# A change to a kernel

A Trainium2 kernel in raw Bass. Each change is traced through the code before it is run; then its result is given, and at the end why.

## The inputs

From the reference program:

~~~python
kernel_name = 'mk_seq_preln_d2_jaxref_r8_0fda52'
~~~

The reference program's inputs, by name, type and shape:

~~~text
L0_attn_x: float32 [2, 1024, 128]
L0_attn_norm_attn_w: float32 [128]
L0_attn_Wq: float32 [128, 128]
L0_attn_Wk: float32 [128, 32]
L0_attn_Wv: float32 [128, 32]
L0_attn_Wo: float32 [128, 128]
L0_attn_qn_w: float32 [8]
L0_attn_kn_w: float32 [8]
L0_attn_ssm_norm_w: float32 [128]
L0_attn_Wx: float32 [128, 320]
L0_attn_Wdt: float32 [64, 128]
L0_attn_bdt: float32 [128]
L0_attn_A_log: float32 [128, 128]
L0_attn_Dp: float32 [128]
L0_attn_Wsel: float32 [128, 128]
L0_attn_bsel: float32 [128]
L0_attn_sel_gate: float32 [128]
L0_attn_Wimp: float32 [128, 128]
L0_attn_bimp: float32 [128]
L0_attn_Wg: float32 [128, 128]
L0_attn_bg: float32 [128]
L0_attn_Wout: float32 [128, 128]
L0_attn_norm_ffn_w: float32 [128]
L0_attn_W1: float32 [128, 1024]
L0_attn_W2: float32 [512, 128]
L0_ffn_scores: float32 [512, 8]
L0_ffn_expert_weights: float32 [512, 2]
L0_ffn_expert_indices: int32 [512, 2]
L0_ffn_w1: float32 [8, 128, 512]
L0_ffn_w2: float32 [8, 512, 128]
L0_ffn_bias: float32 [128]
L1_attn_W_dq: float32 [32, 128]
L1_attn_W_uq: float32 [128, 32]
L1_attn_W_dkv: float32 [32, 128]
L1_attn_W_uk: float32 [128, 32]
L1_attn_W_uv: float32 [128, 32]
L1_attn_W_o: float32 [128, 128]
L1_ffn_w_r1: float32 [128, 32]
L1_ffn_b_r1: float32 [32]
L1_ffn_w_r2: float32 [32, 8]
L1_ffn_b_r2: float32 [8]
L1_ffn_w_h1: float32 [128, 32]
L1_ffn_b_h1: float32 [32]
L1_ffn_w_h2: float32 [32, 1]
L1_ffn_b_h2: float32 [1]
L1_ffn_expert_w1: float32 [8, 256, 64]
L1_ffn_expert_b1: float32 [8, 64]
L1_ffn_expert_w2: float32 [8, 64, 384]
L1_ffn_expert_b2: float32 [8, 384]
L1_ffn_w_s1: float32 [256, 64]
L1_ffn_b_s1: float32 [64]
L1_ffn_w_s2: float32 [64, 384]
L1_ffn_b_s2: float32 [384]
L1_ffn_shared_weight: float32 []
L1_ffn_w_f1: float32 [128, 256]
L1_ffn_b_f1: float32 [256]
L1_ffn_w_f2: float32 [256, 128]
L1_ffn_b_f2: float32 [128]
L1_ffn_integration_weight: float32 [128]
L1_ffn_mu: float32 [128]
~~~

## The kernel

This version passes the check below. Parts that the changes do not touch are left out, as marked.

~~~python
import numpy as np
import concourse.bass as bass
from concourse import mybir
from contextlib import ExitStack, contextmanager
F32 = mybir.dt.float32
BF16 = mybir.dt.bfloat16
I32 = mybir.dt.int32
ALU = mybir.AluOpType
ACT = mybir.ActivationFunctionType
AX = mybir.AxisListType
D = 128
BATCH, SEQ = 2, 1024
T = BATCH * SEQ
BLK = 512
# ... lines 15 to 44 left out
        self.nc, self.ctx = nc, ctx
# ... lines 46 to 54 left out
    def sb(self, name, shape, dt=F32, ctx=None):
        return (ctx or self.ctx).enter_context(self.nc.sbuf_tensor(name, shape, dt))
    def sem(self, name):
        s = self.sem_ctx.enter_context(self.nc.semaphore(name))
        self.sems.append(s)
        return s
# ... lines 61 to 63 left out
        ctx = ExitStack()
# ... lines 65 to 73 left out
        for ctx, _ in self.stale:
# ... lines 75 to 80 left out
    def m(self, name, rows=128, lo=0, n=None):
        o = MOFF[name] + lo
        return self.mats[0:rows, o:o + (MATS[name] - lo if n is None else n)]
    def m_at(self, name, rows, cols=None):
# ... lines 85 to 87 left out
    def c(self, name, rows=128):
# ... lines 89 to 103 left out
def normalise(k, tag, src, ncols, outs, groups=1, eps=1e-5, centre=None):
# ... lines 105 to 107 left out
    with ExitStack() as ctx:
# ... lines 109 to 127 left out
        with nc.Block() as block:
            @block.tensor
            def _(pe):
# ... lines 131 to 141 left out
                for b in range(nb):
# ... lines 143 to 146 left out
                    for j in range(per):
                        jt = b * per + j
                        if groups == 1:
                            lhs = r[:, jt:jt + 1].to_broadcast([128, 128])
                        else:
                            lhs = rx[:, jt * groups:(jt + 1) * groups, :].rearrange("p g d -> p (g d)")
                        last = nc.tensor.matmul(k.bank[4 + b % 2][:, sl(j, TILE)], lhs, k.m("ident"),
                                                start=True, stop=True)
                    last.then_inc(spread, 1)
            @block.scalar
            def _(act):
                for b in range(nb):
                    if centre is not None:
                        act.wait_ge(src_ready, b + 1)
                    nc.scalar.activation(sq[:, sl(b)], src[:, sl(b)], ACT.Square).then_inc(squared, 1)
                act.wait_ge(var_ready, 1)
                nc.scalar.activation(sd[:, :], ve[:, :], ACT.Sqrt).then_inc(sd_ready, 1)
            @block.vector
            def _(dve):
                link = linker(dve, own)
                if centre is not None:
                    for b in range(nb):
                        dve.wait_ge(centred, b + 1)
                        nc.vector.tensor_copy(src[:, sl(b)], k.bank[b][:, :]).then_inc(src_ready, 1)
                dve.wait_ge(stat_done, 1)
                nc.vector.tensor_scalar_add(ve[:, :], stat, eps).then_inc(var_ready, 1)
                dve.wait_ge(sd_ready, 1)
                link(nc.vector.reciprocal(r[:, :], sd[:, :]))
                link(nc.vector.tensor_tensor(t[:, :], r[:, :], r[:, :], ALU.mult))
                link(nc.vector.tensor_tensor(t[:, :], t[:, :], ve[:, :], ALU.mult))
                link(nc.vector.tensor_scalar(t[:, :], t[:, :], -0.5, 1.5, ALU.mult, ALU.add))
                if groups == 1:
                    nc.vector.tensor_tensor(r[:, :], r[:, :], t[:, :], ALU.mult).then_inc(r_ready, 1)
                else:
                    wide = [128, width, HD]
                    nc.vector.tensor_tensor(rx[:, :, :], r[:, :].unsqueeze(2).to_broadcast(wide),
                                            t[:, :].unsqueeze(2).to_broadcast(wide), ALU.mult).then_inc(r_ready, 1)
                if centre is not None:
                    dve.wait_ge(src_ready, nb)
                for b in range(nb):
                    dve.wait_ge(spread, b + 1)
                    for out, w in outs:
                        nc.vector.scalar_tensor_tensor(out[:, sl(b)], src[:, sl(b)], 1.0 if w is None else w,
                                                       k.bank[4 + b % 2][:, :], ALU.mult, ALU.mult)\
                            .then_inc(scaled, 1)
Q_ORDER = [0, 0, 0, 1, 1, 1, 2, 2, 2]
K_ORDER = [0, 1, 2] * 3
def attention(k, tag, q_lin, k_lin, k_heads, v, causal, attn_t, front, units, tok=None, residual=False):
    nc = k.nc
    scale = float(HD) ** -0.5
# ... lines 197 to 203 stand in the diff
    CONSTS = 3 if causal else 1
    RING = 3
    with ExitStack() as ctx:
        qa = [k.sb(f"{tag}_qa{i}", [128, 4, SEQ], BF16, ctx) for i in range(RING)]
        ka = [k.sb(f"{tag}_ka{i}", [128, nk, SEQ], BF16, ctx) for i in range(RING)]
        qu = [k.sb(f"{tag}_qu{i}", [128, 4, SEQ], BF16, ctx) for i in range(2)]
        ku = [k.sb(f"{tag}_ku{i}", [128, nk, BLK], BF16, ctx) for i in range(2)]
        probs = [k.sb(f"{tag}_probs{i}", [128, 2, BLK], F32, ctx) for i in range(4)]
        mx = k.sb(f"{tag}_mx", [128, QT, 4], F32, ctx)
        mneg = k.sb(f"{tag}_mneg", [128, QT, 4], F32, ctx)
        mres = k.sb(f"{tag}_mres", [128, QT, 4], F32, ctx)
        mparts = k.sb(f"{tag}_mparts", [128, QT, 3, 4], BF16, ctx)
        mrow = k.sb(f"{tag}_mrow", [12, 2, BLK], BF16, ctx)
        osb = k.sb(f"{tag}_osb", [128, BLK], F32, ctx)
        rden = k.sb(f"{tag}_rden", [128, 4, 4], F32, ctx)
        if tok is None:
# ... lines 220 to 225 stand in the diff
        scores_exp = [k.bank[4], k.bank[5]]
        out_acc = k.bank[6]
        turned = k.bank[7]
        max_units = []
        for qt in range(QT):
            for j in range(4):
                max_units.append((qt, j, SEQ if not causal else (qt + 1) * TILE))
        exp_units = []
        for qb in range(2):
            for kt in range(QT if not causal else 4 * (qb + 1)):
                c0 = max(0, kt * TILE - qb * BLK) if causal else 0
                for hp in range(2):
                    exp_units.append((qb, kt, hp, c0))
        NM, NE = len(max_units), len(exp_units)
        half_end = [max(s for s, u in enumerate(exp_units) if u[0] == qb) for qb in range(2)]
        MID = half_end[0] + 1
        DUE = MID - 6 if not causal else MID - 5
        cost = [n + 70 for _, _, n in max_units]
        own_from = min(n for n in range(NM + 1) if sum(cost[n:]) * NE <= sum(cost) * (DUE + 1))
        stream = [(0, n) for n in range(own_from, NM)] + [(1, n) for n in range(own_from)]
        places, done, spent = [], 0, 0
        for place in range(2 * NE):
            upto = done
            while upto < NM and spent + cost[stream[upto][1]] / 2 <= sum(cost) * (place + 1) / (2 * NE):
                spent += cost[stream[upto][1]]
                upto += 1
            places.append(stream[done:upto])
            done = upto
        assert done == NM
        first_half = sum(1 for u in max_units if u[0] < QT // 2)
        assert own_from >= first_half
        def slot_of(unit):
            return next(p for p in range(2 * NE) if unit in places[p]) // 2
        done_half = [slot_of((1, first_half - 1)), slot_of((0, NM - 1))]
# ... lines 260 to 267 stand in the diff
        mturned = [k.sem(f"{tag}_mturned{h}") for h in range(2)]
        mrow_ready = [k.sem(f"{tag}_mrow_ready{h}") for h in range(2)]
        mrow_sent = [k.sem(f"{tag}_mrow_sent{h}") for h in range(2)]
        exp_scored = k.sem(f"{tag}_exp_scored")
        probs_ready = k.sem(f"{tag}_probs_ready")
        pv_done = k.sem(f"{tag}_pv_done")
        osb_ready = k.sem(f"{tag}_osb_ready")
        oturned = k.sem(f"{tag}_oturned")
        normed = k.sem(f"{tag}_normed")
        own_dve = k.sem(f"{tag}_own_dve")
        own_norm = k.sem(f"{tag}_own_norm")
        final_turned = k.sem(f"{tag}_final_turned")
        final_copied = k.sem(f"{tag}_final_copied")
        vst = [k.sb(f"{tag}_vst{i}", [128, QT, nk, 32], F32, ctx) for i in range(2)]
        vst_cleared = k.sem(f"{tag}_vst_cleared")
        vstaged = k.sem(f"{tag}_vstaged")
        first_of = [min(i for i, u in enumerate(units) if u[1] == b) for b in range(2)]
        front.borrow(probs, qa, ka, ident_b, const_ready)
        def load_k(eng, i, j):
            g, b = units[i]
            heads = slice(g, g + 1) if shared else slice(4 * g, 4 * g + 4)
            eng.dma_start(ka[i % RING][HD * j:HD * j + HD, :, :], k_lin[K_ORDER[j], :, heads, sl(b, SEQ)])\
                .then_inc(loaded[i % 2], 16)
        with nc.Block() as block:
            @block.sync
            def _(sp):
                def load_part(i, p):
                    g, b = units[i]
# ... lines 296 to 303 stand in the diff
                        if K_ORDER[j] == p:
                            load_k(sp, i, j)
                        if Q_ORDER[j] == p:
                            sp.dma_start(qa[i % RING][HD * j:HD * j + HD, :, :],
                                         q_lin[Q_ORDER[j], :, 4 * g:4 * g + 4, sl(b, SEQ)]).then_inc(loaded[i % 2], 16)
                def load(i):
                    for p in range(3):
                        load_part(i, p)
                def rows(i, half):
                    sp.wait_ge(mrow_ready[half], i + 1)
                    for p in range(3):
                        sp.dma_start(qa[i % RING][MROW + p:MROW + p + 1, :, sl(half)],
                                     mrow[4 * p:4 * p + 4, half, :]).then_inc(mrow_sent[half], 16)
                def mirror(i):
                    sp.wait_ge(loaded[i % 2], 18 * 16 * (i // 2 + 1))
                    if i >= 2:
                        sp.wait_ge(max_taken, NM * (i - 1))
                    sp.dma_start(qu[i % 2][64:128, :, :], qa[i % RING][0:64, :, :]).then_inc(mirrored, 16)
# ... lines 322 to 352 stand in the diff
                    nc.gpsimd.tensor_copy(mask_kq[:, :], k.m("mask_kq")).then_inc(const_ready, 1)
                    nc.gpsimd.tensor_copy(mask_qk[:, :], k.m("mask_qk")).then_inc(const_ready, 1)
                pool.wait_ge(const_ready, CONSTS)
                for i in range(2):
                    nc.gpsimd.memset(vst[i][:, :, :, :], 0.0).then_inc(vst_cleared, 1)
# ... lines 358 to 368 stand in the diff
                    return 0 if shared else j
                def max_unit(i, n):
                    qt, j, w = max_units[n]
                    if n == 0:
                        pe.wait_ge(mirrored, 32 * (i + 1))
                    pe.wait_ge(max_taken, NM * i + max(n - 1, 0))
                    out = scores_max[n % 2]
                    for lo in range(0, w, BLK):
                        hi = min(lo + BLK, w)
                        diag = causal and hi == w
                        if lo == 0:
                            lhs, rhs = qa[i % RING][0:64, j, sl(qt, TILE)], ka[i % RING][0:64, kj(j), 0:hi]
                        else:
                            lhs, rhs = qu[i % 2][64:128, j, sl(qt, TILE)], ku[i % 2][64:128, kj(j), 0:hi - BLK]
                        ins = nc.tensor.matmul(out[:, lo:hi], lhs, rhs, start=True, stop=not diag)
                        if diag:
                            ins = nc.tensor.matmul(out[:, w - TILE:w], ident_b[:, :], mask_qk[:, :], start=False,
                                                   stop=True)
                    ins.then_inc(max_scored, 1)
                def turn_max(i, half):
                    pe.wait_ge(mparts_ready[half], i + 1)
                    if i > 0:
                        pe.wait_ge(normed, 2 * i - 1 + half)
                    for t in range(4):
                        last = nc.tensor.matmul(turned[0:12, sl(t, TILE)],
                                                mparts[:, 4 * half + t, :, :].rearrange("p a j -> p (a j)"),
                                                ident_b[:, :], start=True, stop=True)
                    last.then_inc(mturned[half], 1)
                def exp_unit(i, s):
# ... lines 398 to 403 stand in the diff
                        if i > 0 or s > 0:
                            pe.wait_ge(probs_ready, 2 * (NE * i + s) + jj - 1)
                        j = 2 * hp + jj
                        out = scores_exp[jj]
                        diag = causal and kt // 4 == qb
                        ins = nc.tensor.matmul(out[:, c0:BLK], ka[i % RING][0:KROWS, kj(j), sl(kt, TILE)],
                                               qa[i % RING][0:KROWS, j, qb * BLK + c0:(qb + 1) * BLK], start=True,
                                               stop=not diag)
                        if diag:
                            ins = nc.tensor.matmul(out[:, c0:c0 + TILE], ident_b[:, :], mask_kq[:, :],
                                                   start=False, stop=True)
                        ins.then_inc(exp_scored, 1)
                def pv_quad(i, kt_slot, vstage, part):
                    qb, kt, _, c0 = exp_units[kt_slot]
                    if part == 0:
                        pe.wait_ge(probs_ready, 2 * (NE * i + kt_slot + 2))
                        if kt_slot == 0:
                            pe.wait_ge(vstaged, i + 1)
                        if kt_slot == 0 or kt_slot == MID:
                            pe.wait_ge(osb_ready, 2 * i + qb)
                    mid = (c0 + BLK) // 2
                    cols = slice(c0, mid) if part == 0 else slice(mid, BLK)
                    for j in range(4):
                        last = nc.tensor.matmul(out_acc[32 * j:32 * j + 32, cols], vstage[:, kt, kj(j), :],
                                                probs[(kt_slot + j // 2) % 4][:, j % 2, cols],
                                                start=kt == 0 and part == 0,
                                                stop=kt_slot + 1 == half_end[qb], skip_group_check=True)
                    if part == 1:
                        last.then_inc(pv_done, 2)
                def turn_out(i, qb):
                    pe.wait_ge(osb_ready, 2 * i + qb + 1)
                    pe.wait_ge(normed, 2 * i + qb)
                    if qb == 0:
                        pe.wait_ge(mrow_ready[1], i + 1)
                    elif i + 1 < UNITS:
                        pe.wait_ge(mrow_ready[0], i + 2)
                    for t in range(4):
                        last = nc.tensor.matmul(turned[:, sl(t, TILE)], osb[:, sl(t, TILE)], k.m("ident"),
                                                start=True, stop=True)
                    last.then_inc(oturned, 1)
                def first_pass(i, place):
                    for ahead, n in places[place]:
                        if i + ahead < UNITS:
                            max_unit(i + ahead, n)
                def body(i):
                    for s in range(NE):
                        odd = s % 2 == 1
                        if odd and s > 1:
                            products_with_v = (i, s - 3, vst[i % 2])
# ... lines 453 to 462 left out
                        if s == done_half[0] + 2 and i + 1 < UNITS:
# ... lines 464 to 471 left out
                front.tensor_first(pe)
                pe.wait_ge(const_ready, CONSTS)
                for n in range(own_from):
                    max_unit(0, n)
                    front.tensor_second(pe, n)
                    if n == first_half + 1:
                        turn_max(0, 0)
                for i in range(UNITS):
                    body(i)
                for part in range(2):
                    pv_quad(UNITS - 1, NE - 2, vst[1], part)
                turn_out(UNITS - 1, 1)
# ... lines 484 to 492 left out
            def _(act):
                def rows(i, half):
                    act.wait_ge(mturned[half], i + 1)
                    if i > 0:
                        act.wait_ge(mrow_sent[half], 48 * i)
                    nc.scalar.copy(mrow[:, half, :], turned[0:12, :]).then_inc(mrow_ready[half], 1)
# ... lines 499 to 502 left out
                def body(i):
                    for s in range(NE):
# ... lines 505 to 515 left out
                        if s == 3 and i + 1 < UNITS:
# ... lines 517 to 519 left out
                        if s == done_half[0] + 2 and i + 1 < UNITS:
                            rows(i + 1, 0)
                def stage(i):
# ... lines 523 to 527 left out
                    if i == first_of[b]:
                        front.v_wait(act, b)
                    heads = slice(g, g + 1) if shared else slice(4 * g, 4 * g + 4)
                    nc.scalar.copy(vst[i % 2][:, :, :, 0:HD], v[:, b * QT:(b + 1) * QT, heads, :]).then_inc(vstaged, 1)
                front.scalar_first(act)
                front.scalar_second(act)
                stage(0)
                rows(0, 0)
                front.scalar_third(act)
                for i in range(UNITS):
                    body(i)
                out_copy(UNITS - 1, 1)
# ... lines 540 to 543 left out
            def _(dve):
# ... lines 545 to 566 left out
                def out_norm(i, qb):
# ... lines 568 to 574 left out
                    nc.vector.tensor_tensor(dst, tv[:, :, :, 0:8],
                                            rden[:, :, :].unsqueeze(3).to_broadcast([128, 4, 4, 8]), ALU.mult)\
                        .then_inc(normed, 1)
                def body(i):
                    for s in range(NE):
                        for ahead, n in places[2 * s] + places[2 * s + 1]:
                            if i + ahead < UNITS:
# ... lines 582 to 584 left out
                            if (ahead, n) == (1, first_half - 1) and i + 1 < UNITS:
# ... lines 586 to 590 left out
                front.vector_first(dve)
                for n in range(own_from):
                    take_max(0, n)
                    front.vector_second(dve, n)
                    if n == first_half - 1:
                        combine(0, 0)
                for i in range(UNITS):
                    body(i)
                out_norm(UNITS - 1, 1)
# ... lines 600 to 630 left out
def one(lhs, rhs, rows=slice(0, 128), cols=slice(0, BLK)):
    return [(rows, cols, lhs, rhs, True, True)]
class HybridFront:
    Q_BANK = [0, 2, 1, 3]
    ROT_BANK = [1, 3, 6, 0]
    def __init__(self, k, d, ctx, x_in, consts_in, rest_in, hc, rall, v, work):
# ... lines 637 to 645 left out
        self.tq = k.sb("rope_q", [128, 2, SEQ], ctx=ctx)
# ... lines 647 to 665 left out
        self.hc_dve = k.sem("front_hc_dve")
        self.hc_act = k.sem("front_hc_act")
        self.sqc_ready = k.sem("front_sqc_ready")
        self.stat_c_done = k.sem("front_stat_c_done")
        self.q_made = k.sem("front_q_made")
        self.sqq_ready = k.sem("front_sqq_ready")
        self.k_made = k.sem("front_k_made")
        self.sqk_ready = k.sem("front_sqk_ready")
        self.rot_made = k.sem("front_rot_made")
        self.kr_made = k.sem("front_kr_made")
        self.s_made = k.sem("front_s_made")
        self.y0_ready = k.sem("front_y0_ready")
        self.rall_ready = k.sem("front_rall_ready")
        self.cos_done = k.sem("front_cos_done")
        self.sin_done = k.sem("front_sin_done")
        self.roped = k.sem("front_roped")
        self.spread_made = k.sem("front_spread_made")
        self.unit_ready = k.sem("front_unit_ready")
        self.rest_first = k.sem("front_rest_first")
        self.rest_second = k.sem("front_rest_second")
        self.own_act = k.sem("front_own_act")
        self.own_dve = k.sem("front_own_dve")
        self.v_made = k.sem("front_v_made")
        self.rs_made = k.sem("front_rs_made")
        self.rs_copied = k.sem("front_rs_copied")
        self.v_taken = k.sem("front_v_taken")
        self.part_ready = [[k.sem(f"front_part_ready{h}{p}") for p in range(3)] for h in range(2)]
        self.sent = [[k.sem(f"front_sent{h}{p}") for p in range(3)] for h in range(2)]
    def send(self, sp, h, p):
        sp.wait_ge(self.part_ready[h][p], 2)
        sp.dma_start(self.d["q_lin"][p][:, sl(h, SEQ)], self.qparts[p][:, sl(h, SEQ)]).then_inc(self.sent[h][p], 16)
        sp.wait_ge(self.part_ready[h][p], 3)
        lin = self.d["k_lin"][p, 0:32, sl(h, SEQ)].rearrange("c (n t) -> n c t", n=2)
        sp.dma_start(lin, self.kparts[p][sl(h, 64), :]).then_inc(self.sent[h][p], 16)
    def sync_first(self, sp, load_part):
        k, first = self.k, MOFF["eye96"]
        sp.dma_start(self.tq[:, :, :], self.d["rope_q"]).then_inc(self.tables_in, 16)
        sp.dma_start(self.tk[:, :, :], self.d["rope_k"]).then_inc(self.tables_in, 16)
        sp.dma_start(k.mats[:, first:], self.d["mats"][:, first:]).then_inc(self.rest_in, 16)
        self.send(sp, 0, 0)
        self.send(sp, 0, 1)
        load_part(0, 0)
        self.send(sp, 0, 2)
        load_part(0, 1)
        load_part(0, 2)
    def sync_second(self, sp):
        for p in range(3):
            self.send(sp, 1, p)
# ... lines 714 to 720 stand in the diff
    def v_wait(self, act, b):
        act.wait_ge(self.v_taken, 4)
    def scalar_third(self, act):
        pass
    def gpsimd_second(self, pool):
        nc = self.k.nc
        kr = slice(64, 128)
        for b in (2, 3):
            pool.wait_ge(self.unit_ready, b + 2)
            pool.wait_ge(self.part_ready[1][0], b - 1)
            nc.gpsimd.tensor_tensor(self.q_rest[b], self.q_main[b], self.qparts[0][:, sl(b)], ALU.subtract)\
                .then_inc(self.rest_second, 1)
        pool.wait_ge(self.unit_ready, 6)
        pool.wait_ge(self.part_ready[1][0], 3)
        pool.wait_ge(self.rest_second, 2)
        nc.gpsimd.tensor_tensor(self.k_rest[kr, :], self.k_main[kr, :], self.kparts[0][kr, :], ALU.subtract)\
            .then_inc(self.rest_second, 1)
        for b in (2, 3):
            pool.wait_ge(self.rest_second, 3)
            pool.wait_ge(self.part_ready[1][1], b - 1)
            nc.gpsimd.tensor_tensor(self.qparts[2][:, sl(b)], self.q_rest[b], self.qparts[1][:, sl(b)], ALU.subtract)\
                .then_inc(self.part_ready[1][2], 1)
        pool.wait_ge(self.part_ready[1][2], 2)
        pool.wait_ge(self.part_ready[1][1], 3)
        nc.gpsimd.tensor_tensor(self.kparts[2][kr, :], self.k_rest[kr, :], self.kparts[1][kr, :], ALU.subtract)\
            .then_inc(self.part_ready[1][2], 1)
    def tensor_first(self, pe):
        k, nc = self.k, self.k.nc
        bank, wc = k.bank, self.wc
        def c(b, n):
            pe.wait_ge(self.x_in[b // 2], 16)
            nc.tensor.matmul(bank[n][:, :], k.m("center"), k.x[:, sl(b)], start=True, stop=True)\
                .then_inc(self.c_made, 1)
        def q(b):
            pe.wait_ge(self.x_in[b // 2], 16)
            nc.tensor.matmul(bank[self.Q_BANK[b]][:, :], wc[:, 0:128], k.x[:, sl(b)], start=True, stop=True)\
                .then_inc(self.q_made, 1)
        def rot(b):
            nc.tensor.matmul(bank[self.ROT_BANK[b]][:, :], self.wr[:, 0:128], k.x[:, sl(b)], start=True, stop=True)\
                .then_inc(self.rot_made, 1)
        def narrow(n, h, weights, sem):
            for b in (2 * h, 2 * h + 1):
                last = nc.tensor.matmul(bank[n][sl(b, 32), :], weights, k.x[:, sl(b)], start=True, stop=True)
            last.then_inc(sem, 1)
        def stat_c(n, h):
            pe.wait_ge(self.sqc_ready, 2 * h + 2)
            for b in (2 * h, 2 * h + 1):
                last = nc.tensor.matmul(bank[n][sl(b, 32), :], k.m("stat_c"), self.sqc[b % 2][:, :], start=True,
# ... lines 769 to 958 left out
        rows = slice(0, 64)
# ... lines 960 to 1003 left out
    def vector_second(self, dve, n):
        k, nc = self.k, self.k.nc
        if n == 10:
            dve.wait_ge(self.v_made, 1)
            dve.wait_ge(self.rs_copied, 1)
            for j in range(4):
                nc.vector.tensor_tensor(self.v[:, :, :, :].rearrange("p (b j) g d -> p j b g d", j=4)[:, j],
                                        k.bank[6].rearrange("p (b j g d) -> p j b g d", b=NBLK, j=4, g=KV)[:, j],
                                        self.rs_tok[:, sl(j, 4)].unsqueeze(2).unsqueeze(3)
                                        .to_broadcast([128, NBLK, KV, HD]), ALU.mult)\
# ... lines 1014 to 1016 left out
def hybrid_attention(k, d, x_in, consts_in, rest_in, hc, rall, attn_t):
    with ExitStack() as ctx:
# ... lines 1019 to 1021 left out
        front = HybridFront(k, d, ctx, x_in, consts_in, rest_in, hc, rall, v, work)
        attention(k, "attn0", by_head(d["q_lin"]), by_head(d["k_lin"][:, 0:32]), KV, v, False, attn_t, front,
# ... lines 1024 to 1037 left out
def prepare_scan(k, d, ctx, hc, rall, bt, ct, b_turned, x_turned, xparts, sel, onehot, a_neg):
# ... lines 1039 to 1051 left out
    ones_set = k.sem("prep_ones")
# ... lines 1053 to 1073 left out
    sent = k.sem("prep_sent")
# ... lines 1075 to 1088 left out
    with nc.Block() as block:
        @block.tensor
        def _(pe):
            def product(what, b):
# ... lines 1093 to 1100 left out
                elif what == "z":
                    pe.wait_ge(dr_ready, b + 1)
                    pe.wait_ge(ones_set, 1)
# ... lines 1104 to 1115 left out
                elif what == "r1":
                    rows = sl(b, 32)
                    ins = nc.tensor.matmul(out[:, :], k.m_at("spread_1", rows).to_broadcast([32, 128]), rall[rows, :],
# ... lines 1119 to 1128 left out
            for b in range(NB):
                rows = sl(b, 32)
                nc.tensor.matmul(k.bank[4 + b][:, :], k.m_at("spread_s", rows).to_broadcast([32, 128]), rall[rows, :],
# ... lines 1132 to 1230 left out
        def _(pool):
            nc.gpsimd.memset(dr[R_DT:R_DT + 1, :], 1.0).then_inc(ones_set, 1)
            pool.wait_ge(ones_set, 1)
# ... lines 1234 to 1249 left out
        def _(sp):
            for h in range(2):
                sp.wait_ge(delta_ready, 2 * h + 2)
                sp.dma_start(d["dt_rows"][:, sl(h, SEQ)], delta[:, sl(h, SEQ)]).then_inc(sent, 16)
            for p, ready in enumerate((high_ready, middle_ready, low_ready)):
                sp.wait_ge(ready, NB)
                for g in range(4):
                    sp.dma_start(xparts[32 * p:32 * p + 32, g, :], parts[p][32 * g:32 * g + 32, :]).then_inc(sent, 16)
            sp.wait_ge(sent, 16 * 14)
    k.free_stale()
def scan_states(k, ctx, bt, ct, a_neg, dt_rows, xparts, b_turned, x_turned, sel, onehot, ssm_in):
# ... lines 1261 to 1266 left out
    dt = [k.sb(f"dt{i}", [128, SEQ], ctx=ctx) for i in range(4)]
    da = [k.sb(f"da{i}", [128, SEQ], ctx=ctx) for i in range(4)]
    st = [k.sb(f"st{i}", [128, SEQ], ctx=ctx) for i in range(4)]
    hc = [k.sb(f"hc{i}", [128, SEQ], ctx=ctx) for i in range(8)]
# ... lines 1271 to 1293 left out
    UNITS = 16
    STEPS = D // UNITS
# ... lines 1296 to 1305 left out
    with nc.Block() as block:
        @block.sync
        def _(sp):
            def load(b, jj, n):
                row = dt_rows[bass.ds(32 * (n % 4) + 4 * jj + n // 4, 1), b * SEQ:(b + 1) * SEQ]
                u = UNITS * step_of(b, jj) + n
                after(sp, decay_ready, u - 3, u, 4)
                sp.dma_start(dt[n % 4][:, :], row.to_broadcast([128, SEQ])).then_inc(dt_arrived[n % 4], 16)
            for b in range(2):
                for n in range(UNITS):
                    load(b, 0, n)
                with sp.Fori(1, STEPS) as jj:
                    for n in range(UNITS):
                        load(b, jj, n)
        @block.tensor
        def _(pe):
            def fill(b, jj, n):
                s = step_of(b, jj)
                u = UNITS * s + n
# ... lines 1325 to 1341 left out
                w = sel[:, bass.ds(4 * jj + n // 4, 1)].to_broadcast([96, 128])
                for h in range(2):
                    cols = slice(b * SEQ + h * BLK, b * SEQ + (h + 1) * BLK)
                    last = nc.tensor.matmul(pair[:, h, :], w, xparts[:, n % 4, cols], start=True, stop=True)
                last.then_inc(dtx_spread, 1)
            def reduce(b, jj, jp, h):
                s = step_of(b, jj)
                if h == 0:
                    pe.wait_ge(col_ready, 4 * s + jp + 1)
                    pe.wait_ge(hc_ready, UNITS * s + 4 * jp + 4)
# ... lines 1352 to 1357 left out
            def open_sums():
                for h in range(2):
                    nc.tensor.matmul(y_bank[h][:, :], zero[:, :], zero[:, 0:1].to_broadcast([128, BLK]), start=True,
                                     stop=False, skip_group_check=True)
            def close_sums():
                for h in range(2):
                    last = nc.tensor.matmul(y_bank[h][:, :], zero[:, :], zero[:, 0:1].to_broadcast([128, BLK]),
                                            start=False, stop=True, skip_group_check=True)
                last.then_inc(y_done, 1)
            def step(b, jj, last):
                first = isinstance(jj, int) and jj == 0
                for n in range(UNITS):
# ... lines 1370 to 1382 left out
                    if n + AHEAD < UNITS:
                        fill(b, jj, n + AHEAD)
                    elif not last:
                        fill(b, jj + 1, n + AHEAD - UNITS)
                    elif b == 0:
                        fill(1, 0, n + AHEAD - UNITS)
# ... lines 1389 to 1401 left out
        def _(act):
            nc.scalar.activation(k.warm[:, :], k.m("ident")[0:1, 0:1], ACT.Exp)
            def columns(b, jj):
                s = step_of(b, jj)
                after(act, decay_ready, UNITS * s, s, 1)
# ... lines 1407 to 1413 left out
            def decay(b, jj, n):
                jp, g = n // 4, n % 4
                s = step_of(b, jj)
                u = UNITS * s + n
# ... lines 1418 to 1428 left out
            def step(b, jj):
                columns(b, jj)
                for n in range(UNITS):
# ... lines 1432 to 1439 left out
        def _(dve):
            nc.vector.memset(zero[:, :], 0.0).then_inc(zeroed, 1)
            def unit(b, jj, n):
                s = step_of(b, jj)
                u = UNITS * s + n
                pair = k.pair[PAIR[n]]
                if n in SPREAD:
                    made = spread_index(b, jj, n) + 1
                    dve.wait_ge(dtx_spread, made)
                    b_rows = bt[:, b * SEQ:(b + 1) * SEQ].rearrange("p (h t) -> p h t", h=2)
# ... lines 1450 to 1460 left out
            def take_sums(b):
                dve.wait_ge(y_done, b + 1)
                for h in range(2):
                    cols = slice(b * SEQ + h * BLK, b * SEQ + (h + 1) * BLK)
# ... lines 1465 to 1467 left out
            for b in range(2):
                for n in range(UNITS):
# ... lines 1470 to 1472 left out
                with dve.Fori(1, STEPS) as jj:
                    for n in range(UNITS):
# ... lines 1475 to 1477 left out
        def _(pool):
            def unit(b, jj, n):
                s = step_of(b, jj)
                u = UNITS * s + n
# ... lines 1482 to 1486 left out
                if n == POOLED - 6:
                    pool.wait_ge(now_copied, 2 * s + 2)
                    after(pool, pool_turned, s, s, 1)
                    one_channel = x_now[:, :, POOLED % 4, POOLED // 4:POOLED // 4 + 1].to_broadcast([128, 8, 128])
# ... lines 1491 to 1493 left out
                nc.gpsimd.tensor_tensor(hc[n % 8][:, :], st[n % 4][:, :], ct[:, b * SEQ:(b + 1) * SEQ], ALU.mult)\
                    .then_inc(hc_ready, 1)
            for b in range(2):
                for n in range(UNITS):
                    unit(b, 0, n)
                with pool.Fori(1, STEPS) as jj:
                    for n in range(UNITS):
                        unit(b, jj, n)
class MiddleFront:
    GLU_ORDER = [0, 2, 3, 1]
    CHUNKS = FF0 // 128
    def __init__(self, k, d, ctx, attn_t, ssm_in, v):
# ... lines 1506 to 1517 left out
        self.rows = k.sb("moe_rows", [3 * EXPERTS, MOE_T], BF16, ctx)
# ... lines 1519 to 1567 left out
        self.sent = [[k.sem(f"mid_sent{h}{p}") for p in range(3)] for h in range(2)]
    def borrow(self, probs, qa, ka, ident_b, const_ready):
# ... lines 1570 to 1577 left out
        self.gy0, self.gya, self.norms = (self.attn_t[:, sl(b)] for b in (0, 2, 3))
        self.evac = [self.w1[:, i, :] for i in range(4)]
        self.halves = []
        for slot in (2, 1):
            pieces = [t[slot].rearrange("p h t -> p (h t)")[:, sl(i, SEQ)] for t in (qa, ka) for i in range(4)]
            self.halves.append((pieces[0:3], pieces[4:7]))
        self.ident_b, self.const_ready = ident_b, const_ready
    def part(self, which, p, b):
        return self.halves[b // 2][which][p][:, sl(b % 2)]
    def send(self, sp, h, p):
        sp.wait_ge(self.part_ready[h][p], 4)
        for which, lin in enumerate((self.d["q_lin"], self.d["k_lin"])):
            sp.dma_start(lin[p][:, sl(h, SEQ)], self.halves[h][which][p]).then_inc(self.sent[h][p], 16)
    def sync_first(self, sp, load_part):
        d = self.d
        sp.dma_start(self.idx_i[:, :, :], d["moe_idx"]).then_inc(self.small_in, 16)
        sp.dma_start(self.wgt[:, :, :], d["moe_wgt"]).then_inc(self.small_in, 16)
        sp.dma_start(self.w1[:, :, :], d["moe_w1"]).then_inc(self.moe_in, 16)
        sp.dma_start(self.w2[:, :, :, :], d["moe_w2"]).then_inc(self.moe_in, 16)
        for p in range(3):
            self.send(sp, 1, p)
        for p in range(3):
            load_part(0, p)
    def sync_second(self, sp):
        for p in range(3):
            self.send(sp, 0, p)
    def gpsimd_first(self, pool):
        k, nc = self.k, self.k.nc
        self.k.clear_stale(pool)
        done = 0
        for b in blocks(T):
            if b:
                nc.gpsimd.tensor_scalar_add(k.x[:, sl(b)], k.x[:, sl(b)], k.c("moe_bias")).then_inc(self.based, 1)
                pool.wait_ge(self.based, b)
            pool.wait_ge(self.x1_ready, b + 1)
            nc.gpsimd.tensor_tensor(k.x[:, sl(b)], k.x[:, sl(b)], k.hn[:, sl(b)], ALU.add).then_inc(self.base_ready, 1)
    def gpsimd_second(self, pool):
        nc = self.k.nc
        steps = [(b, which) for b in (1, 0) for which in range(2)]
        for n, (b, which) in enumerate(steps):
            pool.wait_ge(self.evac_ready, n + 1)
            pool.wait_ge(self.part_ready[0][0], n + 1)
            nc.gpsimd.tensor_tensor(self.evac[n], self.evac[n], self.part(which, 0, b), ALU.subtract)\
                .then_inc(self.rest_pool, 1)
            if n:
                self.low(pool, n - 1, *steps[n - 1])
        self.low(pool, 3, *steps[3])
    def low(self, pool, n, b, which):
        pool.wait_ge(self.rest_pool, n + 1)
# ... lines 1627 to 1635 stand in the diff
    def group_stats(self, n, members):
        nc, k = self.k.nc, self.k
        for i, slot in enumerate(members):
            last = nc.tensor.matmul(k.bank[n][sl(i, 32), :], k.m("mean128").to_broadcast([128, 32]), self.csq[slot],
                                    start=True, stop=True, skip_group_check=True)
        last.then_inc(self.group_made, 1)
    def group_spread(self, pe, i, n):
        nc, k = self.k.nc, self.k
        rows = sl(i, 32)
        nc.tensor.matmul(k.bank[n][:, :], k.m_at("spread_f", rows).to_broadcast([32, 128]), self.norms[rows, :],
                         start=True, stop=True).then_inc(self.spread_made, 1)
    def project(self, pe, b, nq, nk, nv):
        nc, k = self.k.nc, self.k
        x = k.hn[:, sl(b)]
        nc.tensor.matmul(k.bank[nq][:, :], self.fold[:, 0:128], x, start=True, stop=True).then_inc(self.proj_made, 1)
        nc.tensor.matmul(k.bank[nk][:, :], self.wkv[:, 0:128], x, start=True, stop=True).then_inc(self.proj_made, 1)
        for j in range(4):
            last = nc.tensor.matmul(k.bank[nv][:, sl(j, TILE)], k.hn[:, sl(4 * b + j, TILE)], self.wkv[:, 128:256],
                                    start=True, stop=True)
        last.then_inc(self.proj_made, 1)
    def tensor_first(self, pe):
        k, nc = self.k, self.k.nc
        bank, order, NC = k.bank, self.GLU_ORDER, self.CHUNKS
        def merge(b):
            nc.tensor.matmul(bank[b][:, :], k.m("Wo"), self.attn_t[:, sl(b)], start=True, stop=False)
            nc.tensor.matmul(bank[b][:, :], k.m("Wout"), self.ssm_in[:, sl(b)], start=False, stop=True)\
                .then_inc(self.merged, 1)
        def stat(b):
            pe.wait_ge(self.squared, b + 1)
            nc.tensor.matmul(bank[4 + b][:, :], k.m("mean128").to_broadcast([128, 128]), self.sq[b % 2], start=True,
                             stop=True).then_inc(self.stat_made, 1)
        merge(0)
        merge(1)
        stat(0)
        merge(2)
        stat(1)
        merge(3)
        stat(2)
        stat(3)
        def up(n):
            b, c = order[n // NC], n % NC
            if c == 0:
                pe.wait_ge(self.xf_ready, b + 1)
            if n == 0:
                pe.wait_ge(self.x1_ready, NBLK)
            if n >= 2:
                pe.wait_ge(self.glu_ready, n - 1)
            xf = self.attn_t[:, sl(b)]
            nc.tensor.matmul(bank[n % 2][:, :], k.m("W1", lo=c * 128, n=128), xf, start=True, stop=True)
# ... lines 1685 to 1747 left out
        def weights(e):
# ... lines 1749 to 1754 left out
            nc.tensor.matmul(bank[4 + e % 2][:, :], self.pick[:, e:e + 1].to_broadcast([3 * EXPERTS, 128]),
# ... lines 1756 to 1817 left out
    def scalar_first(self, act):
# ... lines 1819 to 1832 left out
        def centred_square(i, n, slot):
# ... lines 1834 to 1836 left out
            nc.scalar.activation(self.csq[slot], bank[n][:, :], ACT.Square).then_inc(self.csq_ready, 1)
# ... lines 1838 to 1907 left out
        for which in range(2):
# ... lines 1909 to 1913 left out
        for which in range(2):
# ... lines 1915 to 1919 left out
    def vector_first(self, dve):
# ... lines 1921 to 1936 left out
        def token_weights():
            nt = MOE_T // TILE
            shape = [128, nt, EXPERTS]
            iota = k.m("iota8").unsqueeze(1).to_broadcast(shape)
            dve.wait_ge(self.small_in, 32)
            link(nc.vector.tensor_copy(self.idx[:, :, :], self.idx_i[:, :, :]))
            for c in range(2):
                link(nc.vector.tensor_tensor(self.tmp[:, :, c, :], self.idx[:, :, c:c + 1].to_broadcast(shape), iota,
                                             ALU.is_equal))
                link(nc.vector.tensor_tensor(self.tmp[:, :, c, :], self.tmp[:, :, c, :],
                                             self.wgt[:, :, c:c + 1].to_broadcast(shape), ALU.mult))
# ... lines 1948 to 1967 left out
        def keep(i, n, slot):
            dve.wait_ge(self.csq_ready, i + 1)
            nc.vector.tensor_copy(self.c_kept[slot], bank[n][:, :]).then_inc(self.c_copied, 1)
# ... lines 1971 to 1977 left out
        def normed(i, n, out, slot, sem):
            dve.wait_ge(self.spread_made, i + 1)
            dve.wait_ge(self.c_copied, 3 if i < 3 else 5)
            nc.vector.tensor_tensor(out, self.c_kept[slot], bank[n][:, :], ALU.mult).then_inc(sem, 1)
# ... lines 1982 to 2052 left out
def latent_layer(k, d, attn_t, ssm_in):
    with ExitStack() as ctx:
        v = k.sb("v1", [128, NT, HEADS, HD], ctx=ctx)
        front = MiddleFront(k, d, ctx, attn_t, ssm_in, v)
        attention(k, "attn1", by_head(d["q_lin"]), by_head(d["k_lin"]), HEADS, v, True, attn_t, front,
# ... lines 2058 to 2118 left out
def route(k, ctx, masks, mixw, picks, shared_w):
# ... lines 2120 to 2136 left out
    b_r2 = k.m("b_r2").unsqueeze(1).to_broadcast([128, NT, EXPERTS])
# ... lines 2138 to 2143 left out
    with nc.Block() as block:
        @block.vector
        def _(dve):
            link = linker(dve, own)
            shape = [128, NT, EXPERTS]
            iota = k.m("iota8").unsqueeze(1).to_broadcast(shape)
            for c in range(2):
                link(nc.vector.tensor_reduce(best[:, :, c], lg[:, :, :], AX.X, ALU.max))
                link(nc.vector.tensor_tensor(t8[:, :, :], lg[:, :, :], best[:, :, c:c + 1].to_broadcast(shape),
# ... lines 2153 to 2155 left out
                if c == 0:
                    link(nc.vector.tensor_tensor(t8[:, :, :], idx[:, :, 0:1].to_broadcast(shape), iota, ALU.is_equal))
# ... lines 2158 to 2160 left out
            for c in range(2):
                for copy in range(3):
                    nc.vector.tensor_tensor(tok[:, :, c, sl(copy, EXPERTS)], idx[:, :, c:c + 1].to_broadcast(shape),
                                            iota, ALU.is_equal)
            nc.vector.tensor_copy(sel[:, :, :], k.m("ident", PICK_ROWS, n=EXPERTS).unsqueeze(2)
                                  .to_broadcast([PICK_ROWS, EXPERTS, EH]))
            link(nc.vector.tensor_reduce(weight_rows[:, :], k.m("ident", PICK_ROWS, lo=3 * EXPERTS, n=3), AX.X,
                                         ALU.add))
            nc.vector.tensor_copy(sel_w[:, :], weight_rows[:, :].to_broadcast([PICK_ROWS, 128]))
# ... lines 2170 to 2214 left out
def refine(k, ctx, xi, masks, mixw, picks, shared_w, w2, b2w, half_b, hb2, arrived, y):
# ... lines 2216 to 2275 left out
    with nc.Block() as block:
        @block.tensor
        def _(pe):
# ... lines 2279 to 2326 left out
            def halt_third(u):
                pe.wait_ge(halt_hid, 3 * u + 2)
                nc.tensor.matmul(k.bank[7][:, :], k.m("w_h2", 32).to_broadcast([32, 128]), hh[:, :], start=True,
# ... lines 2330 to 2540 left out
def build_program(nc, d, y):
    with ExitStack() as ctx:
        k = Core(nc, ctx)
        scratch = {}
        for name, rows in (("q", HEADS), ("k", HEADS)):
# ... lines 2546 to 2552 left out
        with nc.Block() as block:
# ... lines 2554 to 2558 left out
            def _(sp):
                for h in range(2):
                    sp.dma_start(k.x[:, sl(h, SEQ)], d["x"][:, sl(h, SEQ)]).then_inc(x_in[h], 16)
# ... lines 2562 to 2579 left out
def constants():
# ... lines 2581 to 2601 left out
    ang = np.arange(SEQ, dtype=np.float32)[None] * inv_freq.astype(np.float32)[i % 4][:, None]
# ... lines 2603 to 2605 left out
def lay_out(inp):
# ... lines 2607 to 2641 left out
    put("one", np.ones(128, np.float32))
# ... lines 2643 to 2664 left out
def kernel(**inputs):
# ... lines 2666 to 2676 left out
    return r.results[0]["out_y"].T.reshape(BATCH, SEQ, D).copy()
~~~

## The check

Each version is built for the chip and then run in the instruction-level simulator with its race detector on. The run must end, and the outputs must be finite and agree with the reference within bounds. A version can fail by a data race, a semaphore race, a deadlock, NaN or inf, wrong values, a read of memory that it has not written, or a refusal by the build. The simulator fills memory that was never written with NaN and refuses most reads of bytes that still belong to an earlier tile.

## Change 1, to the kernel above

~~~diff
--- before.py
+++ after.py
@@ -197,7 +197,7 @@
     shared = k_heads == GROUPS
     nk = 1 if shared else 4
     ROWS = 9 * HD
-    MROW = 96
+    MROW = ROWS
     KROWS = MROW + 3
     QT = SEQ // TILE
     UNITS = 2 * GROUPS
@@ -220,6 +220,7 @@
             tok = k.sb(f"{tag}_tok", [128, T], F32, ctx)
         attn_tok = tok[:, :].rearrange("p (t m) -> p t m", m=HEADS * HD)
         ident_b = k.sb(f"{tag}_identb", [128, 128], BF16, ctx)
+        ones = k.sb(f"{tag}_ones", [3, SEQ], BF16, ctx)
         mask_kq = k.sb(f"{tag}_maskkq", [128, 128], BF16, ctx)
         mask_qk = k.sb(f"{tag}_maskqk", [128, 128], BF16, ctx)
         scores_max = [p.rearrange("p h t -> p (h t)") for p in k.pair[0:2]]
@@ -260,8 +261,8 @@
         loaded = [k.sem(f"{tag}_loaded{i}") for i in range(2)]
         mirrored = k.sem(f"{tag}_mirrored")
         const_ready = k.sem(f"{tag}_const")
-        q_cleared = [k.sem(f"{tag}_q_cleared{i}") for i in range(RING)]
-        k_cleared = [k.sem(f"{tag}_k_cleared{i}") for i in range(RING)]
+        ones_set = k.sem(f"{tag}_ones_set")
+        ones_in = [k.sem(f"{tag}_ones_in{i}") for i in range(RING)]
         max_scored = k.sem(f"{tag}_max_scored")
         max_taken = k.sem(f"{tag}_max_taken")
         mparts_ready = [k.sem(f"{tag}_mparts_ready{h}") for h in range(2)]
@@ -296,8 +297,10 @@
                     if i == first_of[b]:
                         sp.wait_ge(front.sent[b][p], 32)
                     if i < RING and p == 0:
-                        sp.wait_ge(q_cleared[i], 1)
-                        sp.wait_ge(k_cleared[i], 2)
+                        front.before_ring(sp, i)
+                        sp.wait_ge(ones_set, 1)
+                        sp.dma_start(ka[i][MROW:KROWS, :, :], ones[:, :].unsqueeze(1).to_broadcast([3, nk, SEQ]))\
+                            .then_inc(ones_in[i], 16)
                     elif p == 0:
                         sp.wait_ge(exp_scored, 2 * NE * (i - RING + 1))
                     for j in range(9):
@@ -322,31 +325,28 @@
                     sp.dma_start(ku[i % 2][64:128, :, :], ka[i % RING][0:64, :, BLK:SEQ]).then_inc(mirrored, 16)
                 front.sync_first(sp, load_part)
                 mirror(0)
-                rows(0, 0)
                 if first_of[1 - units[0][1]] == 1:
+                    rows(0, 0)
                     front.sync_second(sp)
                     load(1)
+                    mirror(1)
                 else:
                     load(1)
+                    mirror(1)
+                    rows(0, 0)
                     front.sync_second(sp)
                 for i in range(UNITS):
-                    if i + 1 < UNITS:
+                    if 0 < i < UNITS - 1:
                         mirror(i + 1)
+                    rows(i, 1)
                     if i + 2 < UNITS:
                         load(i + 2)
-                    rows(i, 1)
                     if i + 1 < UNITS:
                         rows(i + 1, 0)
             @block.gpsimd
             def _(pool):
-                def clear(i):
-                    nc.gpsimd.memset(ka[i][64:MROW, :, :], 0.0).then_inc(k_cleared[i], 1)
-                    pool.wait_ge(k_cleared[i], 1)
-                    nc.gpsimd.memset(ka[i][MROW:KROWS, :, :], 1.0).then_inc(k_cleared[i], 1)
-                    pool.wait_ge(k_cleared[i], 2)
-                    nc.gpsimd.memset(qa[i][64:KROWS, :, :], 0.0).then_inc(q_cleared[i], 1)
-                    pool.wait_ge(q_cleared[i], 1)
-                clear(0)
+                nc.gpsimd.memset(ones[:, :], 1.0).then_inc(ones_set, 1)
+                pool.wait_ge(ones_set, 1)
                 front.gpsimd_first(pool)
                 nc.gpsimd.tensor_copy(ident_b[:, :], k.m("ident")).then_inc(const_ready, 1)
                 if causal:
@@ -358,11 +358,7 @@
                     pool.wait_ge(vst_cleared, 2 * i + 1)
                     nc.gpsimd.memset(vst[i][:, :, :, HD:HD + 1], 1.0).then_inc(vst_cleared, 1)
                     pool.wait_ge(vst_cleared, 2 * i + 2)
-                front.before_ring(pool, 1)
-                clear(1)
                 front.gpsimd_second(pool)
-                front.before_ring(pool, 2)
-                clear(2)
             @block.tensor
             def _(pe):
                 def kj(j):
@@ -398,6 +394,8 @@
                     qb, kt, hp, c0 = exp_units[s]
                     if s == 0:
                         pe.wait_ge(mrow_sent[0], 48 * (i + 1))
+                        if i < RING:
+                            pe.wait_ge(ones_in[i], 16)
                     if s == MID:
                         pe.wait_ge(mrow_sent[1], 48 * (i + 1))
                     for jj in range(2):
@@ -714,7 +712,7 @@
         sp.wait_ge(self.rest_in, 16)
     def gpsimd_first(self, pool):
         pool.wait_ge(self.consts_in, 32)
-    def before_ring(self, pool, slot):
+    def before_ring(self, sp, slot):
         pass
     def borrow(self, probs, qa, ka, ident_b, const_ready):
         pass
@@ -1627,9 +1625,9 @@
         pool.wait_ge(self.part_ready[0][1], n + 1)
         self.k.nc.gpsimd.tensor_tensor(self.part(which, 2, b), self.evac[n], self.part(which, 1, b), ALU.subtract)\
             .then_inc(self.part_ready[0][2], 1)
-    def before_ring(self, pool, slot):
-        for p in range(3):
-            pool.wait_ge(self.sent[2 - slot][p], 32)
+    def before_ring(self, sp, slot):
+        for p in range(3 if slot else 0):
+            sp.wait_ge(self.sent[2 - slot][p], 32)
     def centre(self, pe, n, b):
         nc, k = self.k.nc, self.k
         nc.tensor.matmul(k.bank[n][:, :], k.m("center"), k.x[:, sl(b)], start=True, stop=True).then_inc(self.c_made, 1)
~~~

### Trace

1. The diff in order:
- `MROW` goes from 96 to `ROWS` = 9*HD. With HD = 8 (`tv[:, :, :, 0:8]`) it is 72, and `KROWS` goes from 99 to 75.
- A new SBUF tile `ones` [3, 1024] BF16.
- Semaphores `q_cleared` and `k_cleared` (six) go; `ones_set` and `ones_in` (four) come.
- `load_part` calls `front.before_ring(sp, i)`, waits `ones_set`, and sends a DMA into `ka[i][72:75]`.
- SP order: `mirror(1)` moves in front of the loop. In the else branch `rows(0, 0)` moves behind `load(1)` and `mirror(1)`. In the loop `rows(i, 1)` moves in front of `load(i + 2)`.
- Pool: `clear` goes for all three slots, and the memset of `ones` is added.
- PE: `exp_unit` at s == 0 waits `ones_in[i]` for i < 3.
- `before_ring` moves to SP in both fronts. The middle front gives slot 0 no wait.

2. Rows of the score product. Is every row of `ka[i % RING][0:KROWS, ...]` and `qa[...]` written? The loads j = 0..8 write rows 0..71. K rows 72..74 come from the ones DMA, Q rows 72..74 from `qa[i % RING][MROW + p:MROW + p + 1, :, sl(half)]`. The former zero rows 72..95 are no longer read. Half 0 is read from s = 0 behind `mrow_sent[0] >= 48*(i+1)`, half 1 from `MID` behind `mrow_sent[1]`. The matmul starts at partition 0 with 75 rows on both operands, so no later-row start arises. Closed.

3. The ones source. `ones` is memset by Pool with `.then_inc(ones_set, 1)`; SP waits `ones_set >= 1` before the DMA. The source view is [3, nk, 1024] with a repeated middle dimension, the destination [3, nk, 1024] names each element once, and both are BF16. A source may repeat, by the Trainium skill's DMA page. SP issuing a same-dtype copy is legal. Each `ones_in[i]` gets one DMA, 16, and PE waits the full 16. For i >= 3 the rows are still ones, because later loads touch rows 0..71 only. Closed.

4. Ring slots borrowed by the middle front. `for slot in (2, 1)` makes halves[0] live in slot 2 and halves[1] in slot 1. `self.sent[2 - slot][p]` gives sent[1] for slot 1 and sent[0] for slot 2, each awaited at 32 for p = 0..2 before the first write. `sent[0][2]` follows `part_ready[0][2] >= 4`, which follows the four `low` operations and hence their reads. The waits stand at p == 0 on the same SP sequencer that later issues p = 1 and 2. Closed. Space grows by 2 KiB per partition for `ones`; the total cannot be formed from the printed lines. Semaphores fall by two.

5. Loop order. For i = 0: `rows(0,1)`, `load(2)`, `rows(1,0)`. Could `rows(0,1)` need `load(2)`? It needs unit 0's second-half maxima, which stand in `places` with ahead 0 and take their Q and K rows from slot 0 and `mirror(0)`, so not `load(2)`. For i = 1: `mirror(2)` waits loaded[0] >= 576, met by load(2), and max_taken >= NM, met by unit 0. Then `rows(1,1)`, then `load(3)` waits exp_scored >= 2*NE, which is body 0. The last trip, i = UNITS-1, does only `rows(i,1)`. Mirrors are 0, 1 before the loop and 2..UNITS-1 inside it, each once. No cycle appears.

6. Overwrites by the reordered work. `rows(i,1)` writes slot i % 3, last used by unit i-3, and `load(i)` had waited for exp_scored of that unit. `rows(i+1,0)` writes the slot of unit i-2, which is also behind those waits. Closed.

7. The count on `mirrored`. Each mirror does two DMAs, each `.then_inc(mirrored, 16)`. PE waits `mirrored >= 32 * (i + 1)` at n == 0, so 32 for unit 0. Can anything other than mirror(0) supply the 32?
Before the change mirror(1) stood in the loop, after `rows(0, 0)`. That waits `mrow_ready[0] >= 1`, which needs `mturned[0]`, then `mparts_ready[0]`, then maxima of unit 0, then PE past its wait for 32. The old order was therefore tied down.
In the new first branch `rows(0, 0)` still precedes `mirror(1)`. Closed there.
In the new else branch SP runs `mirror(0)`, `load(1)`, `mirror(1)`, `rows(0, 0)`. `load(1)` waits on `ones_set`, perhaps `sent` values, and nothing of `mirrored`. `mirror(1)` waits `loaded[1] >= 288` (18 DMAs of 16), and its `if i >= 2` wait does not apply. No wait ties it to the completion of mirror(0) or to PE passing 32.

8. Does queue order close it? All four DMAs are issued from SP. The Trainium skill's DMA page states that completion is not FIFO per issuing engine, and warns that two DMAs in flight on one semaphore can let a wait pass early, since the later one's engine completions fill the count. Here an engine could lag with both `mirror(0)` DMAs while the other engines' increments from `mirror(0)` and part of mirror(1) bring `mirrored` to 32. PE would then read `qu[0]` or `ku[0]` before they land. The bytes of load(1) were awaited in full, but that does not show all of mirror(0)'s descriptors complete. The question stays open in the code: increments of mirror(1) can meet the wait meant for mirror(0).

9. Is the else branch reached? It runs when `first_of[1 - units[0][1]] != 1`, that is, when unit 1 has the same batch as unit 0. The `units` lists of both calls are left out. The two branches exist for two calls, and in the else branch `load(1)` comes ahead of `sync_second`, which fits a layer whose first two units share a batch. It is likely but not shown.

10. Later trips: mirror(i+1) for i >= 1 follows `rows(i, 0)` of the previous trip, which needs PE past 32*(i+1). With i = 1, mirror(2) follows `rows(1, 0)`, behind PE's wait for 64. Only the pair 0 and 1 is loose.

11. Weighing. Rows, ones, ring reuse and progress all close. The one fault is the shared `mirrored` count between mirror(0) and mirror(1) in the else branch. It is a wait that different increments can meet, on any layer that takes that branch, and a detector would see it at the first unit. The forecast is a semaphore race, with the unseen `units` lists as the main doubt.

Verdict before the run: it fails with a semaphore race (chance of passing: 27 in 100).

### Result

The version failed with a semaphore race.

~~~text
SemaphoreRace: PE (I-11234) waits for semaphore $153 attn1_mirrored >= 32, which can be met by SP (I-10578) (incremented it to 16), SP (I-10579) (incremented it to 32) and also by SP (I-10604) (incremented it to 48), SP (I-10605) (incremented it to 64): on hardware the wait may pass after either.
~~~

## Trying a fix

Step 7 found this fault. The message's increments to 16 and 32 are `mirror(0)`'s, and those to 48 and 64 are `mirror(1)`'s, in the else branch of `attn1`. A count per unit parity separates them while keeping the new order.

~~~diff
--- before.py
+++ after.py
@@ -260,5 +260,5 @@
         done_half = [slot_of((1, first_half - 1)), slot_of((0, NM - 1))]
         loaded = [k.sem(f"{tag}_loaded{i}") for i in range(2)]
-        mirrored = k.sem(f"{tag}_mirrored")
+        mirrored = [k.sem(f"{tag}_mirrored{i}") for i in range(2)]
         const_ready = k.sem(f"{tag}_const")
         ones_set = k.sem(f"{tag}_ones_set")
@@ -322,6 +322,6 @@
                     if i >= 2:
                         sp.wait_ge(max_taken, NM * (i - 1))
-                    sp.dma_start(qu[i % 2][64:128, :, :], qa[i % RING][0:64, :, :]).then_inc(mirrored, 16)
-                    sp.dma_start(ku[i % 2][64:128, :, :], ka[i % RING][0:64, :, BLK:SEQ]).then_inc(mirrored, 16)
+                    sp.dma_start(qu[i % 2][64:128, :, :], qa[i % RING][0:64, :, :]).then_inc(mirrored[i % 2], 16)
+                    sp.dma_start(ku[i % 2][64:128, :, :], ka[i % RING][0:64, :, BLK:SEQ]).then_inc(mirrored[i % 2], 16)
                 front.sync_first(sp, load_part)
                 mirror(0)
@@ -367,5 +367,5 @@
                     qt, j, w = max_units[n]
                     if n == 0:
-                        pe.wait_ge(mirrored, 32 * (i + 1))
+                        pe.wait_ge(mirrored[i % 2], 32 * (i // 2 + 1))
                     pe.wait_ge(max_taken, NM * i + max(n - 1, 0))
                     out = scores_max[n % 2]
~~~

Each wait now counts only its own parity: 32 for units 0 and 1, 64 for units 2 and 3. `mirror(i)` for i >= 2 waits for `max_taken` of unit i-2, so its increments follow the earlier wait on the same semaphore. One semaphore is added, still one fewer than before the change, and no SBUF space. The remaining risk is a left-out use of `mirrored`, or a second race that this one hid. Chance of passing: 88 in 100.

The patched version passed the check.

The run confirms that, with a count per unit parity, the check finds neither this race nor a second fault behind it; the patched version was not run on a chip. The patch cures the fault: `mirror(0)` and `mirror(1)` may still be in flight together, and no order is added. It costs one semaphore and gives up no part of the change. That no left-out line uses `mirrored` was a guess, and the clean build supports it.

## Why change 1 failed

The deciding rule is in the Trainium skill's DMA page: completion is not FIFO per issuing engine, and when two DMAs in flight share a semaphore, the later one's engine completions can fill the count. Before the change the wait on `mrow_ready[0]` inside `rows(0, 0)` kept `mirror(1)` behind PE's first wait. By that page a chip could be harmed too: PE could read `qu[0]` or `ku[0]` before the bytes land.

The trace in hindsight. The forecast was right. Steps 7 and 8 decided it. One side remark is false: step 5 says that unit 0's second-half maxima stand in `places`, but any with n from `first_half` up to `own_from` - 1 are issued before the loop over `body`, by `for n in range(own_from)`. Its conclusion that `rows(0,1)` does not need `load(2)` holds, since they too take their Q and K rows from slot 0 and `mirror(0)`. Step 9 rested on the left-out `units` lists and called the else branch "likely but not shown"; the race reported for `attn1` bears it out for the middle layer, since step 7 closes the first branch. Step 10's claim that only the pair 0 and 1 is loose agrees with the repair, where index 0 is next raised by `mirror(2)`, behind `rows(1, 0)`. The patched version keeps the `ones` DMA, the 72-row layout and the new SP order, which supports the closures in steps 2 to 6.

To carry over. When a DMA is issued earlier on a queue, check whether the moved-over wait was what kept its increments behind another engine's wait on the same semaphore; if so, either give the two DMA groups separate semaphores, or order the later group's increments after that wait or after the increments that the wait counts.
